# A change to a kernel

A Trainium2 kernel in Tile for eight cores. Each change is traced through the code before it is run; then its result is given, and at the end why.

## The inputs

From the reference program:

~~~python
kernel_name = 'mk_flamingo_gated_d1_seqx_r4_b375f2'
~~~

The reference program's inputs, by name, type and shape, before any split over the cores:

~~~text
x: bfloat16 [4, 512, 512]
ctx_1024: bfloat16 [4, 512, 256]
g_xattn: bfloat16 [1]
g_ffn: bfloat16 [1]
L0_xattn_in_proj_w: bfloat16 [512, 256]
L0_xattn_conv_w: bfloat16 [512, 4]
L0_xattn_conv_b: bfloat16 [512]
L0_xattn_x_proj_w: bfloat16 [48, 512]
L0_xattn_dt_proj_w: bfloat16 [512, 16]
L0_xattn_dt_proj_b: bfloat16 [512]
L0_xattn_A_log: bfloat16 [512, 16]
L0_xattn_D: bfloat16 [512]
L0_ffn_W1: bfloat16 [7, 512, 512]
L0_ffn_Wg: bfloat16 [7, 512, 512]
L0_ffn_W2: bfloat16 [7, 512, 512]
L0_ffn_Ws1: bfloat16 [512, 512]
L0_ffn_Wsg: bfloat16 [512, 512]
L0_ffn_Ws2: bfloat16 [512, 512]
L0_ffn_gate_w: bfloat16 [512, 7]
L0_ffn_gate_b: bfloat16 [7]
L0_ffn_biases: bfloat16 [7]
~~~

## The kernel

This version passes the check below. Lines that stand in the diff are not repeated here, as marked.

~~~python
import concourse.bass as bass
from concourse import mybir
from concourse.masks import make_identity
from concourse.kernels.custom_comms.mesh import tile_mesh_alltoall_device, tile_mesh_allgather_device
BF = mybir.dt.bfloat16
F32 = mybir.dt.float32
U32 = mybir.dt.uint32
I32 = mybir.dt.int32
ACT = mybir.ActivationFunctionType
ALU = mybir.AluOpType
AX = mybir.AxisListType
GROUPS = [list(range(8))]
B, L, DX, DM, NS, DR = 4, 512, 512, 256, 16, 16
NE = 7
# ... lines 15 to 33 stand in the diff
        work = es.enter_context(tc.sbuf_pool(name="work", bufs=2))
        dram = es.enter_context(tc.tile_pool(name="dram", bufs=1, space=bass.MemoryType.DRAM))
        psm = es.enter_context(tc.psum_pool(name="psm", bufs=1))
# ... lines 37 to 78 stand in the diff
            xt = const.tile([4 * n, 512], BF, name=f"xt{c}")
# ... lines 80 to 93 stand in the diff
        thr = const.tile([128, 1], F32, name="thr")
        V.tensor_scalar(thr[:], bsort[:, 2:3], -1.001, None, op0=ALU.add)
        cand = const.tile([128, 8], F32, name="cand")
        nact_f = const.tile([128, 1], F32, name="nact_f")
        V.tensor_scalar(cand[:], bsort[:], thr[:], 0.0, op0=ALU.is_ge, op1=ALU.add, accum_out=nact_f[:])
        nact_i = const.tile([128, 1], I32, name="nact_i")
        V.tensor_copy(nact_i[:], nact_f[:])
        bidx_f = const.tile([128, 8], F32, name="bidx_f")
# ... lines 102 to 109 stand in the diff
                t = (pool or const).tile([128, 4, 512], BF, name=f"{nm}_{s}")
                nc.sync.dma_start(out=t[:], in_=src, **kw)
                lst[s] = t
        def load_routed(s, pool=None, **kw):
            e = nc.sync.value_load(bidx[0:1, s:s + 1], min_val=0, max_val=NE - 1)
            load_slot(s, [ins[k][bass.ds(e, 1), :, :].rearrange("o (k p) h -> p (o k) h", p=128) for k in ("L0_ffn_W1", "L0_ffn_Wg", "L0_ffn_W2")], pool, **kw)
        def load_all_weights():
# ... lines 117 to 298 stand in the diff
            return recv
        x1s, xnT, wbc, outp = {}, {}, {}, {}
        def route(c, recv, pool):
            l0, Lc = CHUNKS[c]
            n = Lc // 8
            tk = 4 * n
# ... lines 305 to 314 stand in the diff
            S.copy(x1[:], xp_[:])
            mv = work.tile([tk, 2], F32, name="mv2")
            V.bn_aggr(mv[:], st[:])
            ve = work.tile([tk, 1], F32, name="ve")
            V.tensor_scalar(ve[:], mv[:, 1:2], 1e-5, None, op0=ALU.add)
            r = work.tile([tk, 1], F32, name="r")
            G.tensor_tensor(r[:], ve[:], mhalf[0:tk, 0:1], op=ALU.pow)
            xr = work.tile([tk, 512], BF, name="xr")
            V.tensor_scalar(xr[:], xp_[:], mv[:, 0:1], r[:], op0=ALU.subtract, op1=ALU.mult)
            xnp = misc([128, 4, tk], "xnp", BF)
# ... lines 325 to 374 stand in the diff
                for q in range(2):
                    ht = hp * 2 + q
                    for i, (w, xx) in enumerate(((w1s, xnT[c]), (wgs, xw))):
                        for kt in range(4):
                            T.matmul(hps[:, i, q, :], w[s][:, kt, ht * 128:(ht + 1) * 128], xx[:, kt, :], start=(kt == 0), stop=(kt == 3))
                th = work.tile([128, 2, tk], BF, name="eth")
                S.activation(th[:], hps[:, 0], ACT.Tanh, scale=0.5)
                sl = work.tile([128, 2, tk], BF, name="esl")
                V.scalar_tensor_tensor(sl[:], th[:], 1.0, hps[:, 0], op0=ALU.add, op1=ALU.mult)
                V.tensor_tensor(hid[:, hp * 2:hp * 2 + 2, :], sl[:], hps[:, 1], op=ALU.mult)
            for ht in range(4):
                T.matmul(outp[c][:], hid[:, ht, :], w2s[s][:, ht, :], start=(first and ht == 0), stop=False, skip_group_check=True)
        def finish(c, tail):
            l0, Lc = CHUNKS[c]
            n = Lc // 8
            tk = 4 * n
            ob = tail.tile([tk, 512], BF, name=f"ob{c}")
            V.tensor_tensor(ob[:], outp[c][:], x1s[c][:], op=ALU.add)
            ev = tail.tile([tk, 8, 512], BF, name=f"every{c}")
            tile_mesh_allgather_device(tc, ev[:], ob[:], "R p f -> S p R f", replica_groups=GROUPS)
# ... lines 395 to 407 stand in the diff
        ssm_sb.__exit__(None, None, None)
        with tc.psum_pool(name="tail_ps", bufs=1) as tps, tc.sbuf_pool(name="tail_sb", bufs=1) as tail:
            nact_s = nc.sync.value_load(nact_i[0:1, 0:1], min_val=3, max_val=7)
            for s in range(3, NE):
                load_routed(s, tail, cond=nact_s > s, bounds_check="skip_entire_dma")
            route(1, r1, tps)
            for s in (7, 0, 1, 2):
                expert(1, s, s == 7)
            nact = nc.values_load(nact_i[0:1, 0:1], min_val=3, max_val=7)
            for s in range(3, NE):
                with tc.If(nact > s):
                    for c in range(2):
                        expert(c, s, False)
            for c in range(2):
                finish(c, tail)
~~~

## The check

Each version is built for the chip and then run in the instruction-level simulator with its race detector on. The run must end, and the outputs must be finite and agree with the reference within bounds. A version can fail by a data race, a semaphore race, a deadlock, NaN or inf, wrong values, a read of memory that it has not written, or a refusal by the build. The simulator fills memory that was never written with NaN and refuses most reads of bytes that still belong to an earlier tile. Tile gives a tile its slot at its first write; tiles of one tag take their slots in the order in which the code first writes them, while other ready work may be reordered; a deadlock over slots is found when the kernel is built.

## Change 1, to the kernel above

~~~diff
--- before.py
+++ after.py
@@ -15,19 +15,16 @@
 CHUNKS = [(0, 256), (256, 256)]
 def input_shard_spec():
     return {
-        "ctx_1024": (("core_a", "core_b"), None, None),
-        "L0_xattn_dt_proj_w": ("hbm", None),
-        "L0_xattn_dt_proj_b": ("hbm",),
-        "L0_xattn_A_log": ("hbm", None),
-        "L0_xattn_D": ("hbm",),
+        "ctx_1024": (("core_b", "hbm"), None, None),
+        "L0_xattn_dt_proj_w": ("core_a", None),
+        "L0_xattn_dt_proj_b": ("core_a",),
+        "L0_xattn_A_log": ("core_a", None),
+        "L0_xattn_D": ("core_a",),
     }
 def kernel(tc, ins, outs):
     nc = tc.nc
     out = outs[0]
     V, S, G, T = nc.vector, nc.scalar, nc.gpsimd, nc.tensor
-    pid = nc.sync.partition_id()
-    half = pid % 2
-    pidg = nc.gpsimd.partition_id()
     from contextlib import ExitStack
     with ExitStack() as es:
         const = es.enter_context(tc.sbuf_pool(name="const", bufs=1))
@@ -37,42 +34,43 @@
         ssm_sb = tc.sbuf_pool(name="ssm_sb", bufs=1)
         sp = ssm_sb.__enter__()
         S.preload_act_table_set("exp_and_others")
+        ctx_sb = sp.tile([128, 4, DM], BF, name="ctx_sb")
+        S.dma_start(out=ctx_sb[:], in_=ins["ctx_1024"][0].rearrange("(t p) d -> p t d", p=128))
+        w_sb = sp.tile([128, 2, 2, DM], BF, name="w_sb")
+        nc.sync.dma_start(out=w_sb[:], in_=ins["L0_xattn_in_proj_w"][:, :].rearrange("(h p t) d -> p h t d", h=2, t=2))
+        cw_bf = sp.tile([128, 2, 2, 4], BF, name="cw_bf")
+        nc.sync.dma_start(out=cw_bf[:], in_=ins["L0_xattn_conv_w"][:, :].rearrange("(h p t) k -> p h t k", h=2, t=2))
+        xp_sb = sp.tile([48, 512], BF, name="xp_sb")
+        S.dma_start(out=xp_sb[:], in_=ins["L0_xattn_x_proj_w"][:, :])
+        cb_row = sp.tile([1, 512], BF, name="cb_row")
+        nc.sync.dma_start(out=cb_row[:], in_=ins["L0_xattn_conv_b"][:].unsqueeze(0))
+        dtw_sb = sp.tile([128, 2, DR], BF, name="dtw_sb")
+        S.dma_start(out=dtw_sb[:], in_=ins["L0_xattn_dt_proj_w"][:, :].rearrange("(p t) r -> p t r", t=2))
+        dtb_row = sp.tile([1, 256], BF, name="dtb_row")
+        nc.sync.dma_start(out=dtb_row[:], in_=ins["L0_xattn_dt_proj_b"][:].unsqueeze(0))
+        alog = sp.tile([128, 2, NS], BF, name="alog")
+        S.dma_start(out=alog[:], in_=ins["L0_xattn_A_log"][:, :].rearrange("(p t) r -> p t r", t=2))
+        ident = const.tile([128, 128], BF, name="ident")
+        make_identity(nc, ident[:])
+        pidx_i = const.tile([128, 1], I32, name="pidx_i")
+        G.iota(pidx_i[:], pattern=[[0, 1]], base=0, channel_multiplier=1)
+        pid = nc.sync.partition_id()
+        half_v = nc.vector.partition_id() // 4
+        g_bf = const.tile([128, 2], BF, name="g_bf")
+        G.dma_start(out=g_bf[:, 0:1], in_=ins["g_xattn"][:].unsqueeze(0).broadcast_to([128, 1]))
+        G.dma_start(out=g_bf[:, 1:2], in_=ins["g_ffn"][:].unsqueeze(0).broadcast_to([128, 1]))
+        D_bf = sp.tile([128, 2], BF, name="D_bf")
+        G.dma_start(out=D_bf[:], in_=ins["L0_xattn_D"][:].rearrange("(p t) -> p t", t=2))
         bias_bc = const.tile([128, 8], BF, name="bias_bc")
         V.memset(bias_bc[:], -1e30)
-        biases = ins["L0_ffn_biases"]
-        S.dma_start(out=bias_bc[:, 0:NE], in_=biases[:].unsqueeze(0).broadcast_to([128, NE]))
-        ctx_sb = sp.tile([128, 4, DM], BF, name="ctx_sb")
-        w_sb = sp.tile([128, 4, DM], BF, name="w_sb")
-        cw_bf = sp.tile([128, 4, 4], BF, name="cw_bf")
-        cb_bf = sp.tile([128, 4], BF, name="cb_bf")
-        xp_sb = sp.tile([48, 4, 128], BF, name="xp_sb")
-        wi, cwi, cbi, xpi = (ins["L0_xattn_in_proj_w"], ins["L0_xattn_conv_w"], ins["L0_xattn_conv_b"], ins["L0_xattn_x_proj_w"])
-        for o in range(2):
-            off = (half if o == 0 else 1 - half) * 256
-            nc.sync.dma_start(out=w_sb[:, 2 * o:2 * o + 2, :], in_=wi[bass.ds(off, 256), :].rearrange("(t p) d -> p t d", p=128))
-            nc.sync.dma_start(out=cw_bf[:, 2 * o:2 * o + 2, :], in_=cwi[bass.ds(off, 256), :].rearrange("(t p) k -> p t k", p=128))
-            nc.sync.dma_start(out=cb_bf[:, 2 * o:2 * o + 2], in_=cbi[bass.ds(off, 256)].rearrange("(t p) -> p t", p=128))
-            nc.sync.dma_start(out=xp_sb[:, 2 * o:2 * o + 2, :], in_=xpi[:, bass.ds(off, 256)].rearrange("k (t p) -> k t p", p=128))
-        S.dma_start(out=ctx_sb[:], in_=ins["ctx_1024"][0].rearrange("(t p) d -> p t d", p=128))
-        dtw_sb = sp.tile([128, 2, DR], BF, name="dtw_sb")
-        S.dma_start(out=dtw_sb[:], in_=ins["L0_xattn_dt_proj_w"][:, :].rearrange("(t p) r -> p t r", p=128))
-        alog = sp.tile([128, 2, NS], BF, name="alog")
-        S.dma_start(out=alog[:], in_=ins["L0_xattn_A_log"][:, :].rearrange("(t p) r -> p t r", p=128))
-        dtb_bf = sp.tile([128, 2], BF, name="dtb_bf")
-        S.dma_start(out=dtb_bf[:], in_=ins["L0_xattn_dt_proj_b"][:].rearrange("(t p) -> p t", p=128))
-        D_bf = sp.tile([128, 2], BF, name="D_bf")
-        S.dma_start(out=D_bf[:], in_=ins["L0_xattn_D"][:].rearrange("(t p) -> p t", p=128))
-        g_bf = const.tile([128, 2], BF, name="g_bf")
-        S.dma_start(out=g_bf[:, 0:1], in_=ins["g_xattn"][:].unsqueeze(0).broadcast_to([128, 1]))
-        S.dma_start(out=g_bf[:, 1:2], in_=ins["g_ffn"][:].unsqueeze(0).broadcast_to([128, 1]))
+        G.dma_start(out=bias_bc[:, 0:NE], in_=ins["L0_ffn_biases"][:].unsqueeze(0).broadcast_to([128, NE]))
+        gb_col = const.tile([NE, 1], BF, name="gb_col")
+        G.dma_start(out=gb_col[:], in_=ins["L0_ffn_gate_b"][:].unsqueeze(1))
+        gw_sb = sp.tile([128, 4, NE], BF, name="gw_sb")
+        G.dma_start(out=gw_sb[:], in_=ins["L0_ffn_gate_w"][:, :].rearrange("(k p) e -> p k e", p=128))
         xflat = ins["x"][:, :, :].rearrange("b l d -> (b l) d")
         z_sb = sp.tile([128, 2, 512], BF, name="z_sb")
-        nc.sync.dma_start(out=z_sb[:], in_=xflat[bass.ds(pid * 256, 256), :].rearrange("(t p) d -> p t d", p=128))
-        gb_bc = const.tile([128, 8], BF, name="gb_bc")
-        V.memset(gb_bc[:], 0.0)
-        S.dma_start(out=gb_bc[:, 0:NE], in_=ins["L0_ffn_gate_b"][:].unsqueeze(0).broadcast_to([128, NE]))
-        gw_sb = const.tile([128, 4, NE], BF, name="gw_sb")
-        S.dma_start(out=gw_sb[:], in_=ins["L0_ffn_gate_w"][:, :].rearrange("(k p) e -> p k e", p=128))
+        nc.sync.dma_start(out=z_sb[:], in_=xflat[bass.ds((pid % 4) * 512 + (pid // 4) * 256, 256), :].rearrange("(p t) d -> p t d", t=2))
         xt_sb = []
         for c, (l0, Lc) in enumerate(CHUNKS):
             n = Lc // 8
@@ -80,14 +78,181 @@
             for b in range(4):
                 nc.sync.dma_start(out=xt[b * n:(b + 1) * n, :], in_=ins["x"][b, bass.ds(l0 + pid * n, n), :])
             xt_sb.append(xt)
-        ident = const.tile([128, 128], BF, name="ident")
-        make_identity(nc, ident[:])
         mhalf = const.tile([128, 1], F32, name="mhalf")
         V.memset(mhalf[:], -0.5)
-        pidx_i = const.tile([128, 1], I32, name="pidx_i")
-        G.iota(pidx_i[:], pattern=[[0, 1]], base=0, channel_multiplier=1)
+        halves = const.tile([1, 512], BF, name="halves")
+        V.memset(halves[:], 0.5)
+        xpad = sp.tile([128, 4, 3 + 512], BF, name="xpad")
+        V.memset(xpad[:, :, 0:3], 0.0)
+        ones_r = const.tile([1, 512], BF, name="ones_r")
+        V.memset(ones_r[:], 1.0)
         pidx = const.tile([128, 1], F32, name="pidx")
         V.tensor_copy(pidx[:], pidx_i[:])
+        I4 = sp.tile([128, 128, 4], BF, name="I4")
+        V.tensor_copy(I4[:], ident[:].unsqueeze(2).broadcast_to([128, 128, 4]))
+        diagcw = sp.tile([128, 4, 128, 4], BF, name="diagcw")
+        for e in range(4):
+            V.tensor_tensor(diagcw[:, e], I4[:], cw_bf[:, e // 2, e % 2, :].unsqueeze(1).broadcast_to([128, 128, 4]), op=ALU.mult)
+        I16 = sp.tile([128, 64, NS], BF, name="I16")
+        V.tensor_tensor(I16[:], ident[:, 0:64].unsqueeze(2).broadcast_to([128, 64, NS]), ident[:, 64:128].unsqueeze(2).broadcast_to([128, 64, NS]), op=ALU.add)
+        ssm_ps = tc.psum_pool(name="ssm_ps", bufs=1)
+        sps = ssm_ps.__enter__()
+        def misc(shape, name, dt=F32, bufs=2):
+            return psm.tile(shape, dt, name=name, tag="misc", bufs=bufs)
+        act_order = tc.manual_schedule(engines={mybir.EngineType.Activation})
+        act_order.__enter__()
+        ctxT = sp.tile([128, 2, 512], BF, name="ctxT")
+        for hl_ in range(2):
+            pt = misc([128, 2, 2, 128], "pt", BF)
+            for q in range(2):
+                lt = hl_ * 2 + q
+                for dk in range(2):
+                    T.transpose(pt[:, dk, q, :], ctx_sb[:, lt, dk * 128:(dk + 1) * 128], ident[:])
+            V.tensor_copy(ctxT[:, :, hl_ * 256:hl_ * 256 + 256], pt[:].rearrange("p a b c -> p a (b c)"))
+        WT = sp.tile([128, 2, 4, 128], BF, name="WT")
+        for dk in range(2):
+            pt = sps.tile([128, 4, 128], BF, name="ptw", tag="dbu", bufs=2)
+            for e in range(4):
+                T.transpose(pt[:, e, :], w_sb[:, e // 2, e % 2, dk * 128:(dk + 1) * 128], ident[:])
+            (S.copy if dk else V.tensor_copy)(WT[:, dk], pt[:])
+        An = sp.tile([128, 2, NS], F32, name="An")
+        S.activation(An[:], alog[:], ACT.Exp)
+        V.tensor_scalar(An[:], An[:], -1.0, None, op0=ALU.mult)
+        tg = const.tile([128, 2], F32, name="tg")
+        S.activation(tg[:], g_bf[:], ACT.Tanh)
+        tgh = const.tile([128, 2], F32, name="tgh")
+        V.tensor_scalar(tgh[:], tg[:], 0.5, None, op0=ALU.mult)
+        u = [sp.tile([128, 4, Lc], BF, name=f"u{c}") for c, (l0, Lc) in enumerate(CHUNKS)]
+        def in_proj(c):
+            l0, Lc = CHUNKS[c]
+            for ep in range(2):
+                xp2 = sps.tile([128, 2, Lc], F32, name="xip", tag="dbu", bufs=2)
+                for q in range(2):
+                    for dk in range(2):
+                        T.matmul(xp2[:, q, :], WT[:, dk, ep * 2 + q, :], ctxT[:, dk, l0:l0 + Lc], start=(dk == 0), stop=(dk == 1))
+                (S.copy if ep else V.tensor_copy)(xpad[:, ep * 2:ep * 2 + 2, 3 + l0:3 + l0 + Lc], xp2[:])
+        def conv(c):
+            l0, Lc = CHUNKS[c]
+            for ep in range(2):
+                xc = misc([128, 2, Lc], "xc")
+                for q in range(2):
+                    e = ep * 2 + q
+                    T.matmul(xc[:, q, :], cb_row[0:1, bass.ds((e // 2) * 256 + e % 2, 128, step=2)], halves[:, 0:Lc], start=True, stop=False)
+                    for k in range(4):
+                        T.matmul(xc[:, q, :], diagcw[:, e, :, k], xpad[:, e, l0 + k:l0 + k + Lc], start=False, stop=(k == 3))
+                th = work.tile([128, 2, Lc], BF, name="th")
+                S.activation(th[:], xc[:], ACT.Tanh)
+                V.scalar_tensor_tensor(u[c][:, ep * 2:ep * 2 + 2, :], th[:], 1.0, xc[:], op0=ALU.add, op1=ALU.mult)
+        V.tensor_scalar(cw_bf[:], cw_bf[:], 0.5, None, op0=ALU.mult)
+        in_proj(0)
+        in_proj(1)
+        xpT = sp.tile([128, 4, 48], BF, name="xpT")
+        xq = misc([128, 4, 48], "xq", BF)
+        for e in range(4):
+            T.transpose(xq[:, e, :], xp_sb[:, bass.ds((e // 2) * 256 + e % 2, 128, step=2)], ident[0:48, 0:48])
+        V.tensor_copy(xpT[:], xq[:])
+        dtwT = sp.tile([DR, 2, 128], BF, name="dtwT")
+        dq = misc([DR, 2, 128], "dq", BF)
+        for t in range(2):
+            T.transpose(dq[:, t, :], dtw_sb[:, t, :], ident[:])
+        V.tensor_copy(dtwT[:], dq[:])
+        conv(0)
+        conv(1)
+        uo, dtlo, cbc, db, BT = [], [], [], [], []
+        a0 = {}
+        def xproj(c):
+            l0, Lc = CHUNKS[c]
+            xd = misc([48, Lc], "xd")
+            for e in range(4):
+                T.matmul(xd[:], xpT[:, e, :], u[c][:, e, :], start=(e == 0), stop=(e == 3))
+            dl = sp.tile([DR, Lc], BF, name=f"dtlo{c}")
+            V.tensor_copy(dl[:], xd[0:DR, :])
+            dtlo.append(dl)
+            crow = sp.tile([48, Lc], BF, name=f"crow{c}")
+            S.copy(crow[32:48, :], xd[32:48, :])
+            crow_d = dram.tile([NS, Lc], BF, name=f"crow_d{c}")
+            nc.sync.dma_start(out=crow_d[:], in_=crow[32:48, :])
+            parts = []
+            for i in range(2):
+                cb_t = sp.tile([128, NS // 2, Lc], BF, name=f"cbc{c}_{i}")
+                nc.sync.dma_start(out=cb_t[:], in_=crow_d[i * 8:(i + 1) * 8, :].unsqueeze(0).broadcast_to([128, NS // 2, Lc]))
+                parts.append(cb_t)
+            cbc.append(parts)
+            nq = Lc // 128
+            bt = misc([128, nq, NS], "bt")
+            for q in range(nq):
+                for e in range(4):
+                    T.matmul(bt[:, q, :], u[c][:, e, q * 128:(q + 1) * 128], xpT[:, e, 16:32], start=(e == 0), stop=(e == 3))
+            bts = sp.tile([128, nq, NS], BF, name=f"BT{c}")
+            S.copy(bts[:], bt[:])
+            BT.append(bts)
+            o = sp.tile([128, 2, Lc], BF, name=f"uo{c}")
+            V.tensor_copy(o[:], u[c][:, bass.ds(half_v * 2, 2), :])
+            uo.append(o)
+        delta, du, duT = [], [], []
+        def soft(c):
+            l0, Lc = CHUNKS[c]
+            nq = Lc // 128
+            dl = sp.tile([128, 2, Lc], F32, name=f"delta{c}")
+            dd = sp.tile([128, 2, Lc], BF, name=f"du{c}")
+            dT = sp.tile([128, nq, 2, 128], BF, name=f"duT{c}")
+            dps, exs, lns = [], [], []
+            for t in range(2):
+                dp = misc([128, Lc], "dp")
+                T.matmul(dp[:], dtb_row[0:1, bass.ds(t, 128, step=2)], ones_r[:, 0:Lc], start=True, stop=False)
+                T.matmul(dp[:], dtwT[:, t, :], dtlo[c][:], start=False, stop=True)
+                xm = work.tile([128, Lc], F32, name="xm")
+                V.tensor_scalar(xm[:], dp[:], 30.0, None, op0=ALU.min)
+                dps.append(dp)
+                exs.append(xm)
+            for t in range(2):
+                S.activation(exs[t][:], exs[t][:], ACT.Exp)
+            for t in range(2):
+                ln = work.tile([128, Lc], F32, name="ln")
+                S.activation(ln[:], exs[t][:], ACT.Ln, bias=1.0)
+                V.tensor_tensor(dl[:, t, :], dps[t][:], ln[:], op=ALU.max)
+                (V if c == 0 else G).tensor_tensor(dd[:, t, :], dl[:, t, :], uo[c][:, t, :], op=ALU.mult)
+                tp = misc([128, nq, 128], "tp", BF)
+                for q in range(nq):
+                    T.transpose(tp[:, q, :], dd[:, t, q * 128:(q + 1) * 128], ident[:])
+                (V.tensor_copy if c == 0 else S.copy)(dT[:, :, t, :], tp[:])
+            delta.append(dl)
+            du.append(dd)
+            duT.append(dT)
+            if c:
+                for t in range(2):
+                    a = sp.tile([128, NS], BF, name=f"a0_{c}_{t}")
+                    S.activation(a[:], An[:, t, :], ACT.Exp, scale=dl[:, t, 0:1])
+                    a0[c, t] = a
+            dbs = []
+            for q in range(nq):
+                d = sp.tile([128, 64, NS], BF, name=f"db{c}_{q}")
+                V.tensor_tensor(d[:], I16[:], BT[c][:, q, :].unsqueeze(1).broadcast_to([128, 64, NS]), op=ALU.mult)
+                dbs.append(d)
+            db.append(dbs)
+        sz = sp.tile([128, 2, 512], BF, name="sz")
+        def make_sz():
+            for t in range(2):
+                st = work.tile([128, 6], F32, name="st")
+                V.bn_stats(st[:], z_sb[:, t, :])
+                mv = work.tile([128, 2], F32, name="mv")
+                V.bn_aggr(mv[:], st[:])
+                ve = work.tile([128, 1], F32, name="zve")
+                V.tensor_scalar(ve[:], mv[:, 1:2], 1e-5, None, op0=ALU.add)
+                rs = work.tile([128, 1], F32, name="rs")
+                G.tensor_tensor(rs[:], ve[:], mhalf[:], op=ALU.pow)
+                zn = work.tile([128, 512], BF, name="zn")
+                V.tensor_scalar(zn[:], z_sb[:, t, :], mv[:, 0:1], rs[:], op0=ALU.subtract, op1=ALU.mult)
+                zt = work.tile([128, 512], BF, name="zt")
+                S.activation(zt[:], zn[:], ACT.Tanh, scale=0.5)
+                V.scalar_tensor_tensor(sz[:, t, :], zt[:], 1.0, zn[:], op0=ALU.add, op1=ALU.mult)
+        diagD = sp.tile([128, 2, 128], BF, name="diagD")
+        def make_route_consts():
+            Dv = const.tile([128, 2], F32, name="Dv")
+            G.tensor_copy(Dv[:], D_bf[:])
+            for t in range(2):
+                G.tensor_scalar(diagD[:, t, :], ident[:], Dv[:, t:t + 1], None, op0=ALU.mult)
+        make_route_consts()
         bsort = const.tile([128, 8], BF, name="bsort")
         bidx = const.tile([128, 8], U32, name="bidx")
         V.max_with_indices(bsort[:], bidx[:], bias_bc[:])
@@ -102,8 +267,6 @@
         V.tensor_copy(bidx_f[:], bidx[:])
         sel8 = const.tile([8, 8], BF, name="sel8")
         V.tensor_scalar(sel8[:], bidx_f[0:8, :], pidx[0:8, :], None, op0=ALU.is_equal)
-        sel = const.tile([8, 8, 128], BF, name="sel")
-        V.tensor_copy(sel[:], sel8[:].unsqueeze(2).broadcast_to([8, 8, 128]))
         w1s, wgs, w2s = [None] * 8, [None] * 8, [None] * 8
         def load_slot(s, srcs, pool=None, **kw):
             for lst, nm, src in zip((w1s, wgs, w2s), ("w1", "wg", "w2"), srcs):
@@ -117,182 +280,65 @@
             load_slot(7, [ins[k][:, :].rearrange("(k p) h -> p k h", p=128) for k in ("L0_ffn_Ws1", "L0_ffn_Wsg", "L0_ffn_Ws2")])
             for s in range(3):
                 load_routed(s)
-        cw = const.tile([128, 4, 4], F32, name="cw")
-        V.tensor_copy(cw[:], cw_bf[:])
-        cb = const.tile([128, 4], F32, name="cb")
-        V.tensor_copy(cb[:], cb_bf[:])
-        cbh = const.tile([128, 4], F32, name="cbh")
-        V.tensor_scalar(cbh[:], cb_bf[:], 0.5, None, op0=ALU.mult)
-        dtb = const.tile([128, 2], F32, name="dtb")
-        V.tensor_copy(dtb[:], dtb_bf[:])
-        Dv = const.tile([128, 2], F32, name="Dv")
-        V.tensor_copy(Dv[:], D_bf[:])
-        tg = const.tile([128, 2], F32, name="tg")
-        S.activation(tg[:], g_bf[:], ACT.Tanh)
-        tgh = const.tile([128, 2], F32, name="tgh")
-        V.tensor_scalar(tgh[:], tg[:], 0.5, None, op0=ALU.mult)
-        An = sp.tile([128, 2, NS], F32, name="An")
-        S.activation(An[:], alog[:], ACT.Exp)
-        V.tensor_scalar(An[:], An[:], -1.0, None, op0=ALU.mult)
-        diagD = sp.tile([128, 2, 128], BF, name="diagD")
-        for t in range(2):
-            G.tensor_scalar(diagD[:, t, :], ident[:], Dv[:, t:t + 1], None, op0=ALU.mult)
-        ssm_ps = tc.psum_pool(name="ssm_ps", bufs=1)
-        sps = ssm_ps.__enter__()
-        def misc(shape, name, dt=F32, bufs=2):
-            return psm.tile(shape, dt, name=name, tag="misc", bufs=bufs)
-        diagcw = sp.tile([128, 4, 4, 128], BF, name="diagcw")
-        for t in range(4):
-            for k in range(4):
-                V.tensor_scalar(diagcw[:, t, k, :], ident[:], cw[:, t, k:k + 1], None, op0=ALU.mult)
-        ctxT = sp.tile([128, 2, 3 + 512], BF, name="ctxT")
-        V.memset(ctxT[:, :, 0:3], 0.0)
-        for half_l in range(2):
-            pt = misc([128, 2, 2, 128], "pt", BF)
-            for q in range(2):
-                lt = half_l * 2 + q
-                for dt_ in range(2):
-                    T.transpose(pt[:, dt_, q, :], ctx_sb[:, lt, dt_ * 128:(dt_ + 1) * 128], ident[:])
-            V.tensor_copy(ctxT[:, :, 3 + half_l * 256:3 + half_l * 256 + 256], pt[:].rearrange("p a b c -> p a (b c)"))
-        wc = sp.tile([128, 4, 2, 4, 128], BF, name="wc")
-        for t in range(4):
-            wp = sps.tile([128, 2, 512], F32, name="wp", tag="dbu", bufs=2)
-            for dt_ in range(2):
-                T.matmul(wp[:, dt_, :], w_sb[:, t, dt_ * 128:(dt_ + 1) * 128], diagcw[:, t, :, :].rearrange("p a b -> p (a b)"), start=True, stop=True)
-            for dt_ in range(2):
-                (S.copy if dt_ else V.tensor_copy)(wc[:, t, dt_, :, :].rearrange("p a b -> p (a b)"), wp[:, dt_, :])
-        xpT = sp.tile([128, 4, 48], BF, name="xpT")
-        xq = misc([128, 4, 48], "xq", BF)
-        for t in range(4):
-            T.transpose(xq[:, t, :], xp_sb[:, t, :], ident[0:48, 0:48])
-        V.tensor_copy(xpT[:], xq[:])
-        dtwT = sp.tile([DR, 2, 128], BF, name="dtwT")
-        dq = misc([DR, 2, 128], "dq", BF)
-        for t in range(2):
-            T.transpose(dq[:, t, :], dtw_sb[:, t, :], ident[:])
-        V.tensor_copy(dtwT[:], dq[:])
-        crow_d = dram.tile([NS, 512], BF, name="crow_d")
-        u = sp.tile([128, 4, 512], BF, name="u")
-        delta = sp.tile([128, 2, 512], F32, name="delta")
-        du = sp.tile([128, 2, 512], BF, name="du")
-        duT = sp.tile([128, 4, 2, 128], BF, name="duT")
-        BT = sp.tile([128, 4, NS], F32, name="BT")
-        cbc, dbg = {}, {}
-        def prep(c):
-            l0, Lc = CHUNKS[c]
-            for t in range(4):
-                xc = misc([128, Lc], "xc")
-                i = 0
-                for dt_ in range(2):
-                    for k in range(4):
-                        T.matmul(xc[:], wc[:, t, dt_, k, :], ctxT[:, dt_, l0 + k:l0 + k + Lc], start=(i == 0), stop=(i == 7))
-                        i += 1
-                th = work.tile([128, Lc], BF, name="th")
-                S.activation(th[:], xc[:], ACT.Tanh, bias=cbh[:, t:t + 1], scale=0.5)
-                xb = work.tile([128, Lc], F32, name="xb")
-                V.tensor_scalar(xb[:], xc[:], cb[:, t:t + 1], 0.5, op0=ALU.add, op1=ALU.mult)
-                V.scalar_tensor_tensor(u[:, t, l0:l0 + Lc], th[:], 1.0, xb[:], op0=ALU.add, op1=ALU.mult)
-            xd = misc([48, Lc], "xd")
-            for t in range(4):
-                T.matmul(xd[:], xpT[:, t, :], u[:, t, l0:l0 + Lc], start=(t == 0), stop=(t == 3))
-            dtlo = work.tile([DR, Lc], BF, name="dtlo")
-            V.tensor_copy(dtlo[:], xd[0:DR, :])
-            crow = work.tile([48, Lc], BF, name="crow")
-            S.copy(crow[32:48, :], xd[32:48, :])
-            S.dma_start(out=crow_d[:, l0:l0 + Lc], in_=crow[32:48, :])
-            cb_t = sp.tile([128, NS, Lc], BF, name=f"cbc{c}")
-            S.dma_start(out=cb_t[:], in_=crow_d[:, l0:l0 + Lc].unsqueeze(0).broadcast_to([128, NS, Lc]))
-            cbc[c] = cb_t
-            bt = misc([128, Lc // 128, NS], "bt")
-            for q in range(Lc // 128):
-                for t in range(4):
-                    T.matmul(bt[:, q, :], u[:, t, l0 + q * 128:l0 + (q + 1) * 128], xpT[:, t, 16:32], start=(t == 0), stop=(t == 3))
-            V.tensor_copy(BT[:, l0 // 128:(l0 + Lc) // 128, :], bt[:])
-            for t in range(2):
-                dp = misc([128, Lc], "dp")
-                T.matmul(dp[:], dtwT[:, t, :], dtlo[:], start=True, stop=True)
-                xm = work.tile([128, Lc], F32, name="xm")
-                V.tensor_scalar(xm[:], dp[:], dtb[:, t:t + 1], 30.0, op0=ALU.add, op1=ALU.min)
-                ex = work.tile([128, Lc], F32, name="ex")
-                S.activation(ex[:], xm[:], ACT.Exp)
-                ln = work.tile([128, Lc], F32, name="ln")
-                S.activation(ln[:], ex[:], ACT.Ln, bias=1.0)
-                V.scalar_tensor_tensor(delta[:, t, l0:l0 + Lc], dp[:], dtb[:, t:t + 1], ln[:], op0=ALU.add, op1=ALU.max)
-                V.tensor_tensor(du[:, t, l0:l0 + Lc], delta[:, t, l0:l0 + Lc], u[:, t, l0:l0 + Lc], op=ALU.mult)
-                tp = misc([128, Lc // 128, 128], "tp", BF)
-                for q in range(Lc // 128):
-                    T.transpose(tp[:, q, :], du[:, t, l0 + q * 128:l0 + (q + 1) * 128], ident[:])
-                V.tensor_copy(duT[:, l0 // 128:(l0 + Lc) // 128, t, :], tp[:])
-            for q in range(Lc // 128):
-                lb = l0 // 128 + q
-                db = sp.tile([128, NS, 128], BF, name=f"db{lb}")
-                for n in range(NS):
-                    if c == 0:
-                        V.tensor_scalar(db[:, n, :], ident[:], BT[:, lb, n:n + 1], None, op0=ALU.mult)
-                    else:
-                        S.activation(db[:, n, :], ident[:], ACT.Copy, scale=BT[:, lb, n:n + 1])
-                dbg[lb] = db
-        sz = sp.tile([128, 2, 512], BF, name="sz")
-        def make_sz():
-            for t in range(2):
-                st = work.tile([128, 6], F32, name="st")
-                V.bn_stats(st[:], z_sb[:, t, :])
-                mv = work.tile([128, 2], F32, name="mv")
-                V.bn_aggr(mv[:], st[:])
-                ve = work.tile([128, 1], F32, name="zve")
-                V.tensor_scalar(ve[:], mv[:, 1:2], 1e-5, None, op0=ALU.add)
-                rs = work.tile([128, 1], F32, name="rs")
-                G.tensor_tensor(rs[:], ve[:], mhalf[:], op=ALU.pow)
-                rs2 = work.tile([128, 1], F32, name="rs2")
-                V.tensor_tensor(rs2[:], rs[:], tgh[:, 0:1], op=ALU.mult)
-                zn = work.tile([128, 512], BF, name="zn")
-                V.tensor_scalar(zn[:], z_sb[:, t, :], mv[:, 0:1], rs[:], op0=ALU.subtract, op1=ALU.mult)
-                zs = work.tile([128, 512], BF, name="zs")
-                V.tensor_scalar(zs[:], z_sb[:, t, :], mv[:, 0:1], rs2[:], op0=ALU.subtract, op1=ALU.mult)
-                zt = work.tile([128, 512], BF, name="zt")
-                S.activation(zt[:], zn[:], ACT.Tanh, scale=0.5)
-                V.scalar_tensor_tensor(sz[:, t, :], zt[:], 1.0, zs[:], op0=ALU.add, op1=ALU.mult)
-        hlast = {}
-        def ssm(c):
+        gwp = const.tile([128, 4, NE], BF, name="gwp")
+        def make_gate():
+            gq = misc([NE, 4, 128], "gq", BF)
+            for kt in range(4):
+                T.transpose(gq[:, kt, :], gw_sb[:, kt, :], ident[:])
+            gT = sp.tile([NE, 4, 128], BF, name="gT")
+            S.copy(gT[:], gq[:])
+            gp = misc([128, 4, NE], "gp")
+            for kt in range(4):
+                T.matmul(gp[:, kt, :], gT[:, kt, :], sel8[0:NE, 0:NE], start=True, stop=True)
+            S.copy(gwp[:], gp[:])
+        a0h = {}
+        def ssm(c, hooks={}):
             l0, Lc = CHUNKS[c]
             GN = 1024 // Lc
+            nq = Lc // 128
+            per_bank = 512 // Lc
+            last = c == len(CHUNKS) - 1
             send = const.tile([128, 8, 2, Lc // 8], BF, name=f"send{c}")
             for t in range(2):
-                if c:
-                    a0 = work.tile([128, NS], F32, name="a0")
-                    S.activation(a0[:], An[:, t, :], ACT.Exp, scale=delta[:, t, l0:l0 + 1])
-                    a0h = work.tile([128, NS], BF, name="a0h")
-                    V.tensor_tensor(a0h[:], a0[:], hlast[t][:], op=ALU.mult)
-                hl = const.tile([128, NS], BF, name=f"hl{c}_{t}")
+                if not last:
+                    a0h[c + 1, t] = const.tile([128, NS], BF, name=f"a0h{c}_{t}")
+                pend = []
                 y = sps.tile([128, Lc], F32, name="y", tag="y", bufs=1)
-                T.matmul(y[:], diagD[:, t, :], u[:, t, l0:l0 + Lc], start=True, stop=False)
-                per_bank = 512 // Lc
+                T.matmul(y[:], diagD[:, t, :], uo[c][:, t, :], start=True, stop=False)
                 for g in range(NS // GN):
                     dA = sp.tile([128, GN, Lc], F32, name="dA", bufs=6)
                     G.memset(dA[:, :, 0:1], 0.0)
                     for j in range(GN):
-                        S.activation(dA[:, j, 1:Lc], delta[:, t, l0 + 1:l0 + Lc], ACT.Exp, scale=An[:, t, g * GN + j:g * GN + j + 1])
+                        S.activation(dA[:, j, 1:Lc], delta[c][:, t, 1:Lc], ACT.Exp, scale=An[:, t, g * GN + j:g * GN + j + 1])
+                    if (t, g) in hooks:
+                        hooks[t, g]()
                     pb = sps.tile([128, GN, Lc], F32, name="pb", tag="dbu", bufs=2)
                     for j in range(GN // per_bank):
                         n0 = g * GN + j * per_bank
                         js = slice(j * per_bank, (j + 1) * per_bank)
-                        nq = Lc // 128
                         for q in range(nq):
-                            T.matmul(pb[:, js, q * 128:(q + 1) * 128], duT[:, l0 // 128 + q, t, :], dbg[l0 // 128 + q][:, n0:n0 + per_bank, :],
-                                     start=(q == 0), stop=(q == nq - 1 and not c), skip_group_check=True)
+                            for r in range(2):
+                                T.matmul(pb[:, js, q * 128 + r * 64:q * 128 + r * 64 + 64], duT[c][r * 64:(r + 1) * 64, q, t, :],
+                                         db[c][q][r * 64:(r + 1) * 64, :, n0:n0 + per_bank].rearrange("p l n -> p n l"),
+                                         start=(q == 0 and r == 0), stop=(q == nq - 1 and r == 1 and not c), skip_group_check=True)
                         if c:
-                            T.matmul(pb[:, js, 0:1], ident[:], a0h[:, n0:n0 + per_bank].unsqueeze(2), start=False, stop=True, skip_group_check=True)
+                            T.matmul(pb[:, js, 0:1], ident[:], a0h[c, t][:, n0:n0 + per_bank].unsqueeze(2), start=False, stop=True, skip_group_check=True)
                     h = sp.tile([128, GN, Lc], BF, name="h", bufs=4)
                     V.tensor_tensor_scan(h[:].rearrange("p a b -> p (a b)"), dA[:].rearrange("p a b -> p (a b)"),
                                          pb[:].rearrange("p a b -> p (a b)"), 0.0, op0=ALU.mult, op1=ALU.add)
-                    V.tensor_copy(hl[:, g * GN:(g + 1) * GN], h[:, :, Lc - 1])
+                    gs = slice(g * GN, (g + 1) * GN)
+                    pend.append((gs, h))
+                    if (c + 1, t) in a0:
+                        for ps, ph in pend:
+                            G.tensor_tensor(a0h[c + 1, t][:, ps], a0[c + 1, t][:, ps], ph[:, :, Lc - 1], op=ALU.mult)
+                        pend = []
                     hc = sp.tile([128, GN, Lc], BF, name="hc", bufs=3)
-                    G.tensor_tensor(hc[:], h[:], cbc[c][:, g * GN:(g + 1) * GN, :], op=ALU.mult)
+                    G.tensor_tensor(hc[:], h[:], cbc[c][g * GN // 8][:, (g * GN) % 8:(g * GN) % 8 + GN, :], op=ALU.mult)
                     for j in range(GN):
                         n = g * GN + j
                         T.matmul(y[:], ident[:], hc[:, j, :], start=False, stop=(n == NS - 1))
-                hlast[t] = hl
-                V.tensor_tensor(send[:, :, t, :], y[:].rearrange("p (s l) -> p s l", s=8), sz[:, t, l0:l0 + Lc].rearrange("p (s l) -> p s l", s=8), op=ALU.mult)
+                V.scalar_tensor_tensor(send[:, :, t, :], y[:].rearrange("p (s l) -> p s l", s=8), tgh[:, 0:1],
+                                       sz[:, t, l0:l0 + Lc].rearrange("p (s l) -> p s l", s=8), op0=ALU.mult, op1=ALU.mult)
             recv = const.tile([128, 8, 2, Lc // 8], BF, name=f"recv{c}")
             tile_mesh_alltoall_device(tc, recv[:].rearrange("p a b c -> p a (b c)"), send[:].rearrange("p a b c -> p a (b c)"),
                                       "R p S f -> S p R f", replica_groups=GROUPS)
@@ -305,10 +351,10 @@
             xp_ = misc([tk, 512], "x1p")
             T.matmul(xp_[:], ident[0:tk, 0:tk], xt_sb[c][:], start=True, stop=False, skip_group_check=True)
             rv = work.tile([128, 2, 2, 4, n], BF, name="rv")
-            for t in range(2):
-                V.tensor_copy(rv[:, :, t], recv[:, :, t, :].rearrange("p (b h) l -> p h b l", h=2))
+            for h in range(2):
+                V.tensor_copy(rv[:, h], recv[:, h * 4:(h + 1) * 4].rearrange("p b t l -> p t b l"))
             for kt in range(4):
-                T.matmul(xp_[:, kt * 128:(kt + 1) * 128], rv[:, kt // 2, kt % 2].rearrange("p b l -> p (b l)"), ident[:], start=False, stop=(kt == 3), skip_group_check=True)
+                T.matmul(xp_[:, bass.ds((kt // 2) * 256 + kt % 2, 128, step=2)], rv[:, kt // 2, kt % 2].rearrange("p b l -> p (b l)"), ident[:], start=False, stop=(kt == 3), skip_group_check=True)
             st = work.tile([tk, 6], F32, name="st2")
             V.bn_stats(st[:], xp_[:])
             x1 = const.tile([tk, 512], F32, name=f"x1{c}")
@@ -325,50 +371,43 @@
             for kt in range(4):
                 T.transpose(xnp[:, kt, :], xr[:, kt * 128:(kt + 1) * 128], ident[0:tk, 0:tk])
             xn = const.tile([128, 4, tk], BF, name=f"xnT{c}")
-            V.tensor_copy(xn[:], xnp[:])
+            S.copy(xn[:], xnp[:])
             lg = misc([tk, NE], "lg")
             for kt in range(4):
-                T.matmul(lg[:], xn[:, kt, :], gw_sb[:, kt, :], start=(kt == 0), stop=(kt == 3))
-            lgs = work.tile([tk, NE], F32, name="lgs")
-            V.tensor_tensor(lgs[:], lg[:], gb_bc[0:tk, 0:NE], op=ALU.add)
+                T.matmul(lg[:], xn[:, kt, :], gwp[:, kt, :], start=(kt == 0), stop=False)
+            T.matmul(lg[:], gb_col[:].broadcast_to([NE, tk]), sel8[0:NE, 0:NE], start=False, stop=True)
             mx = work.tile([tk, 1], F32, name="mx")
-            V.tensor_reduce(mx[:], lgs[:], axis=AX.X, op=ALU.max)
-            V.tensor_scalar(mx[:], mx[:], -1.0, None, op0=ALU.mult)
-            pe = work.tile([tk, NE], F32, name="pe")
+            V.tensor_reduce(mx[:], lg[:], axis=AX.X, op=ALU.max, negate=True)
+            pe = work.tile([tk, 8], F32, name="pe")
+            G.memset(pe[:], 0.0)
             ps_ = work.tile([tk, 1], F32, name="psx")
-            S.activation(pe[:], lgs[:], ACT.Exp, bias=mx[:], accum_out=ps_[:])
+            S.activation(pe[:, 0:NE], lg[:], ACT.Exp, bias=mx[:], accum_out=ps_[:])
             rp = work.tile([tk, 1], F32, name="rp")
             V.reciprocal(rp[:], ps_[:])
-            pr = work.tile([tk, 8], F32, name="pr")
-            V.memset(pr[:], 0.0)
-            V.tensor_scalar(pr[:, 0:NE], pe[:], rp[:], None, op0=ALU.mult)
             bi = work.tile([tk, 8], F32, name="bi")
-            V.tensor_tensor(bi[:], pr[:], bias_bc[0:tk, :], op=ALU.add)
+            V.scalar_tensor_tensor(bi[:], pe[:], rp[:], bsort[0:tk, :], op0=ALU.mult, op1=ALU.add)
             b8 = work.tile([tk, 8], F32, name="b8")
             V.max(b8[:], bi[:])
             wm = work.tile([tk, 8], F32, name="wm")
             ws = work.tile([tk, 1], F32, name="ws")
-            V.scalar_tensor_tensor(wm[:], bi[:], b8[:, 2:3], pr[:], op0=ALU.is_ge, op1=ALU.mult, accum_out=ws[:])
+            V.scalar_tensor_tensor(wm[:], bi[:], b8[:, 2:3], pe[:], op0=ALU.is_ge, op1=ALU.mult, accum_out=ws[:])
             V.reciprocal(ws[:], ws[:])
             wf = work.tile([tk, 8], BF, name="wf")
             V.tensor_scalar(wf[:], wm[:], ws[:], tgh[0:tk, 1:2], op0=ALU.mult, op1=ALU.mult)
             V.tensor_copy(wf[:, 7:8], tgh[0:tk, 1:2])
-            wtp = misc([8, tk], "wtp", BF)
-            T.transpose(wtp[:], wf[:], ident[0:tk, 0:tk])
-            wT = work.tile([8, tk], BF, name="wT")
-            V.tensor_copy(wT[:], wtp[:])
             wb = const.tile([128, 8, tk], BF, name=f"wbc{c}")
             for q in range(2):
                 wbp = misc([128, 4, tk], "wbp")
                 for j in range(4):
-                    T.matmul(wbp[:, j, :], sel[:, q * 4 + j, :], wT[:], start=True, stop=True)
+                    s = q * 4 + j
+                    T.matmul(wbp[:, j, :], wf[:, s:s + 1].broadcast_to([tk, 128]), ident[0:tk, 0:tk], start=True, stop=True)
                 S.copy(wb[:, q * 4:(q + 1) * 4, :], wbp[:])
             x1s[c], xnT[c], wbc[c] = x1, xn, wb
             outp[c] = pool.tile([tk, 512], F32, name=f"outp{c}", tag=f"outp{c}", bufs=1)
         def expert(c, s, first):
             tk = CHUNKS[c][1] // 2
             xw = work.tile([128, 4, tk], BF, name="xw")
-            G.tensor_tensor(xw[:], xnT[c][:], wbc[c][:, s, :].unsqueeze(1).broadcast_to([128, 4, tk]), op=ALU.mult)
+            (V if c == 0 else G).tensor_tensor(xw[:], xnT[c][:], wbc[c][:, s, :].unsqueeze(1).broadcast_to([128, 4, tk]), op=ALU.mult)
             hid = work.tile([128, 4, tk], BF, name="hid")
             for hp in range(2):
                 hps = misc([128, 2, 2, tk], "hps")
@@ -395,13 +434,20 @@
             for b in range(4):
                 eng = nc.sync if b % 2 else nc.scalar
                 eng.dma_start(out=out[b, l0:l0 + Lc, :].rearrange("(r j) d -> j r d", r=8), in_=ev[b * n:(b + 1) * n])
-        prep(0)
+        make_sz()
+        xproj(0)
+        S.preload_act_table_set("natural_log_exp_and_others")
+        soft(0)
+        xproj(1)
+        def second():
+            soft(1)
+            S.preload_act_table_set("exp_and_others")
+            make_gate()
+            act_order.__exit__(None, None, None)
+        r0 = ssm(0, {(0, 1): second})
         load_all_weights()
-        make_sz()
-        r0 = ssm(0)
-        prep(1)
+        r1 = ssm(1)
         route(0, r0, psm)
-        r1 = ssm(1)
         for s in (7, 0, 1, 2):
             expert(0, s, s == 7)
         ssm_ps.__exit__(None, None, None)
~~~

### Trace

1. Hunks in order.
 - Shard spec: `ctx_1024` moves to (`core_b`, `hbm`), and the dt, A and D parameters move to `core_a`. `pid`, `half` and `pidg` leave the top of the kernel.
 - Loads: `w_sb` and `cw_bf` become [128,2,2,·] with channel h*256+2p+t. `cb_row`, `dtb_row` and `gb_col` are new, and `z_sb` uses "(p t)".
 - Setup: `xpad`, `I4`, `diagcw` [128,4,128,4], `I16`, `WT`, and `in_proj`, `conv`, `xproj`, `soft`. The fused `wc` is removed. ACT gets a manual order.
 - Gate: `sel` goes and `gwp` comes, in sorted slot order.
 - `ssm`: K=64 matmuls into `pb`, `a0h` products on GpSimd, and a hook.
 - `route`: rank order h*4+b, stepped `xp_` columns, logits in slot order. `expert` moves `xw` to VectorE for c=0.
 - Tail: new call order.

2. Sharding. Do the rank formulas agree? The old code used `half = pid % 2` with `hbm` as the halves axis and `pid * 256` for z, so batch was pid//2. That gives pid = 4·core_a + 2·core_b + hbm. The new batch is therefore pid%4 and the new half is pid//4. The z row is `(pid % 4) * 512 + (pid // 4) * 256`. For pid 0 it is 0, for pid 5 it is 512+256=768, for pid 7 it is 1792 (end 2048). `half_v` is pid//4, and `u[c][:, bass.ds(half_v * 2, 2), :]` selects e=0,1 or e=2,3. `recv[:, h * 4:(h + 1) * 4]` takes ranks 0–3, then 4–7. These agree.

3. Channel order. Weight rows use h, p, t, with e=2h+t. `xp_sb` and `cb_row` use start `(e // 2) * 256 + e % 2`, step 2, count 128. For e=3 the start is 257 and the last index is 511, inside 512. `dtw_sb`, `alog`, `D_bf` and `z_sb` use "(p t)", and `dtb_row` uses start t, step 2. In `route`, `xp_` columns use the same formula. Every consumer matches.

4. Conv arithmetic. Does `u` equal silu of the convolution plus bias? In `conv`, the bias matmul uses `halves`, memset to 0.5, so it contributes cb/2. The tap matmuls use `diagcw[:, e, :, k]` on `xpad`. Then `S.activation(th[:], xc[:], ACT.Tanh)` has no scale, and `u` is (th+1)*xc. With v = conv+cb, silu(v) = (v/2)(1+tanh(v/2)), so `xc` must be v/2. The old code obtained this with `scale=0.5`, `cbh` and the 0.5 in `xb`. The new code therefore needs the taps halved.

5. Where are they halved? `V.tensor_scalar(cw_bf[:], cw_bf[:], 0.5, None, op0=ALU.mult)` stands after `def conv` and just before `in_proj(0)`. The copies of the taps are made earlier: `V.tensor_tensor(diagcw[:, e], I4[:], cw_bf[:, e // 2, e % 2, :]...)`, for e=0,1,2,3, executed where it stands, not inside a function. `I4` is an unscaled copy of `ident`. Dependency tracking makes the in-place scaling a write after those four reads, so it cannot run ahead of them. After it, no printed line reads `cw_bf`; `conv` reads only `diagcw`.

6. Is 0.5 applied anywhere else on the path? `w_sb` is only transposed into `WT`, `ctx_sb` only transposed into `ctxT`, and `xpad` receives plain copies of `xp2`. No. Hence `xc` = conv + cb/2, and `u` = (1+tanh(xc))·xc = silu(2·conv + cb), not silu(conv + cb). For conv=1, cb=0 that is 1.762 against 0.731. The result is finite and wrong on every schedule. `u` feeds `xd`, `bt`, the D term and `du`, then `send` and `x1`. Attenuation comes only from `tgh[:, 0:1]`, whose input value is not printed; an old-style gate of near zero would hide it.

7. `pb` matmuls. For c=0, Lc=256, GN=4, per_bank=2, nq=2. j=0 covers bank 0 of `pb`, j=1 bank 1. In each, q=0,r=0 has `start`, clearing the bank's bits; the other three quarters write disjoint columns 64:128, 128:192, 192:256, and overwrite where bits are clear. Sum: row r*64+l holds `I16`, which is 1 at p mod 64 = l, so output column q*128+r*64+l receives du times B. Correct.

8. Can r=0 and r=1 collide? They use operand partitions 0–63 and 64–127, that is different row tiles, into one bank and the same quadrants. The Trainium skill's PSUM page says different row tiles must not access one bank at the same time and that software must keep them apart; queue order alone is not enough. No wait is printed between them. This is a hardware hazard that remains open. Whether the check's detector reports two accesses of one in-order queue is not shown.

9. `misc` slots in `soft`. dp0 and dp1 take both slots. `tp` for t=0 needs dp0 released, whose last reader is the max on `dps[0]`, earlier in code. `tp` for t=1 needs a free slot, from dp1 or the first `tp`, and its data need the t=1 max, which needs `ln` of t=1. In ACT's fixed order that Ln follows `S.copy` of the first `tp` (c=1), which waits only on transposes and GpSimd's `dd`. No cycle.

10. The hook at (0,1). At g=0 `a0` lacks (1,0), so one `h` waits in `pend`; at g=1 the hook has run `soft(1)` and both entries are drained. One held `h` fits in bufs=4. For t=1 the key exists from g=0. All sixteen columns of `a0h[1,t]` are written before `ssm(1)` reads them. `dd` on GpSimd for c=1 has SBUF operands only.

11. PSUM total: misc 2, `dbu` two of 4 KiB = 4 banks, `y` 1, `outp0` 1, total 8. It fits. SBUF loses 8 KiB of `wc` and half of each `db`; growth is small.

12. Gate. `sel8[e,s]` is 1 when bidx[s]=e, so `gwp` and the `gb_col` matmul give logits in slot order. `bsort` supplies matching biases. `pe` column 7 is memset before the Exp. Normalising by `ws` cancels `rp`. `wf[:, s:s+1]` broadcast against identity gives wf[n,s] on all partitions. Slots match `load_routed`. `make_sz` drops the gate but `send` multiplies by `tgh[:, 0:1]`. These close.

13. Weighing. The unscaled `diagcw` is certain on every schedule and gives finite, wrong `u`. The row-tile sharing of a bank is possible and second. The forecast is wrong values, with a small gate the chief way it could stay within bounds.

Verdict before the run: it gives wrong values (chance of passing: 10 in 100).

### Result

The version failed with a data race.

~~~text
concourse.bass_interp.WorkerRaceCondition: Worker process crashed during simulation: 1 (exit code 1), 2 (exit code 1), 3 (exit code 1), 4 (exit code 1), 5 (exit code 1), 6 (exit code 1), 7 (exit code 1), 8 (exit code 1)
Worker 1 raised bass_rust.PsumBankConflict: PSUM bank conflict (core 0): PE WRITE(pb_462) and the earlier PE WRITE(pb_462) both use PSUM bank 5, partitions 0-31, and nothing orders them: the earlier instruction is PE instruction #224 and engine PE is only synchronized with PE instructions through #198. PSUM collision: two Tensor Engine matmuls from different row tiles (stationary operands at SBUF partitions 0 and 64, tiling mode 64x128) write the same PSUM bank quadrant (partitions 0-127 and 0-127) without ordering. The PE array runs different row tiles of one tiling mode concurrently; on trn2 [cut]
Prior Instruction I-463 :  PE Matmult out=[dt.float32@pb_462_set:[[1024, 128], [256, 2], [1, 64]]] in=[dt.bfloat16@db0_0_420_set:[[1024, 64], [1, 2], [16, 64]], dt.bfloat16@duT0_391_set:[[512, 64], [1, 128]]] start_tensor_calc=True stop_tensor_calc=False tile_size=(64, 128) tile_position=(0, 0) ldweights=False  layer=timed_kernel
Current Instruction I-464 :  PE Matmult out=[dt.float32@pb_462_set+64:[[1024, 128], [256, 2], [1, 64]]] in=[dt.bfloat16@db0_0_420_set+65536:[[1024, 64], [1, 2], [16, 64]], dt.bfloat16@duT0_391_set+32768:[[512, 64], [1, 128]]] start_tensor_calc=False stop_tensor_calc=False tile_size=(64, 128) tile_position=(64, 0) ldweights=False  layer=timed_kernel
Prior Instruction Traceback:
File "kernel.py", line 447, in kernel
r0 = ssm(0, {(0, 1): second})
File "kernel.py", line 321, in ssm
T.matmul(pb[:, js, q * 128 + r * 64:q * 128 + r * 64 + 64], duT[c][r * 64:(r + 1) * 64, q, t, :],
~~~

## Trying a fix

Step 8 named this race: bank 5, I-463 at row position 0 and I-464 at 64, both in `pb_462`. Zero-padding `duT` gives both matmuls all 128 rows, hence one row tile. Steps 4 to 6 hold too: the taps must be halved before `diagcw` copies them.

~~~diff
--- before.py
+++ after.py
@@ -91,4 +91,5 @@
         I4 = sp.tile([128, 128, 4], BF, name="I4")
         V.tensor_copy(I4[:], ident[:].unsqueeze(2).broadcast_to([128, 128, 4]))
+        V.tensor_scalar(cw_bf[:], cw_bf[:], 0.5, None, op0=ALU.mult)
         diagcw = sp.tile([128, 4, 128, 4], BF, name="diagcw")
         for e in range(4):
@@ -144,5 +145,4 @@
                 S.activation(th[:], xc[:], ACT.Tanh)
                 V.scalar_tensor_tensor(u[c][:, ep * 2:ep * 2 + 2, :], th[:], 1.0, xc[:], op0=ALU.add, op1=ALU.mult)
-        V.tensor_scalar(cw_bf[:], cw_bf[:], 0.5, None, op0=ALU.mult)
         in_proj(0)
         in_proj(1)
@@ -196,5 +196,6 @@
             dl = sp.tile([128, 2, Lc], F32, name=f"delta{c}")
             dd = sp.tile([128, 2, Lc], BF, name=f"du{c}")
-            dT = sp.tile([128, nq, 2, 128], BF, name=f"duT{c}")
+            dT = sp.tile([128, nq, 2, 2, 128], BF, name=f"duT{c}")
+            V.memset(dT[:], 0.0)
             dps, exs, lns = [], [], []
             for t in range(2):
@@ -216,5 +217,6 @@
                 for q in range(nq):
                     T.transpose(tp[:, q, :], dd[:, t, q * 128:(q + 1) * 128], ident[:])
-                (V.tensor_copy if c == 0 else S.copy)(dT[:, :, t, :], tp[:])
+                for r in range(2):
+                    (V.tensor_copy if c == 0 else S.copy)(dT[r * 64:(r + 1) * 64, :, t, r, :], tp[r * 64:(r + 1) * 64])
             delta.append(dl)
             du.append(dd)
@@ -319,6 +321,6 @@
                         for q in range(nq):
                             for r in range(2):
-                                T.matmul(pb[:, js, q * 128 + r * 64:q * 128 + r * 64 + 64], duT[c][r * 64:(r + 1) * 64, q, t, :],
-                                         db[c][q][r * 64:(r + 1) * 64, :, n0:n0 + per_bank].rearrange("p l n -> p n l"),
+                                T.matmul(pb[:, js, q * 128 + r * 64:q * 128 + r * 64 + 64], duT[c][:, q, t, r, :],
+                                         db[c][q][:, :, n0:n0 + per_bank].rearrange("p l n -> p n l"),
                                          start=(q == 0 and r == 0), stop=(q == nq - 1 and r == 1 and not c), skip_group_check=True)
                         if c:
~~~

Each `pb` matmul now contracts 128 rows, and the zero half of `duT` removes the other 64 rows' terms, so one row tile writes each bank and the sums stay the same. Halved taps make `xc` half of the biased convolution. `duT` grows by 1 KiB per chunk, 2 KiB in all. SBUF room and a fault later than instruction 464 are the remaining risks; a pass is likelier than not. Chance of passing: 76 in 100.

The patched version passed the check.

The run confirms that the patched version passes; it was not run on a chip. The patch cures the conflict: both matmuls of a pair now use one full-row tile. It keeps the compact `I16` and `db` but gives up the 64-row contractions and any overlap between them, and adds zero rows to `duT`. Neither the padding nor the moved scaling was tested alone. No other printed place needs this mend.

## Why change 1 failed

The deciding rule is in the message and in the Trainium skill's PSUM page: two row tiles of one tiling mode must not write one bank and quadrant unordered, even at disjoint columns. The page reports error 1004 at 4 or more fp32 columns per matmul; each here writes 2×64, so a chip would be harmed too. Before the change, the full-row operand `duT[:, l0 // 128 + q, t, :]` protected these lines.

The trace in hindsight. Step 8 found the pair and the rule, but left it open because "Whether the check's detector reports two accesses of one in-order queue is not shown". The PSUM page leaves it to software to synchronize different row tiles on one bank, Tile adds only queue order, and the printed loop puts r=0 and r=1 back to back, so the conflict was determined by the code. Step 13 then ranked it below the taps as merely "possible". It also comes first in time: the simulator stops inside `ssm(0, ...)`, before any output could be compared.

Step 7 holds for the sums, which is all that it examined; the concurrency of the same matmuls is the subject of step 8.

Steps 4 to 6 stand as arithmetic. The failing run reached no comparison, and no run had the conflict mended with the taps left unscaled, so none has shown the wrong values. The patched version does not have this fault: it moves the 0.5 scaling ahead of the `diagcw` loop.

To carry over. When a change makes matmuls whose operands lie in different row tiles of one tiling mode, check that they do not write the same PSUM bank and quadrant without a wait or an explicit drain between them; disjoint columns and queue order do not separate them. Rank such a conflict above wrong values, since it is met before outputs are compared.
